# A change to a kernel

A Trainium2 kernel in Tile. Each change is traced through the code before it is run; then its result is given, and at the end why.

## The inputs

From the reference program:

~~~python
kernel_name = 'mk_flamingo_gated_d4_seqx_r8_de5c3e'
~~~

The reference program's inputs, by name, type and shape:

~~~text
x: float32 [32, 64, 256]
ctx_2048: float32 [32, 64, 256]
mask_BxSxS2_ff0: float32 [32, 64, 64]
g_xattn: float32 [4]
g_ffn: float32 [4]
L0_xattn_w: float32 [256]
L0_xattn_u: float32 [256]
L0_ffn_Wg: float32 [704, 256]
L0_ffn_Wu: float32 [704, 256]
L0_ffn_Wd: float32 [256, 704]
L0_ffn_Wr: float32 [8, 256]
L0_ffn_Ag: float32 [8, 16, 256]
L0_ffn_Bg: float32 [8, 704, 16]
L0_ffn_Au: float32 [8, 16, 256]
L0_ffn_Bu: float32 [8, 704, 16]
L0_ffn_Ad: float32 [8, 16, 704]
L0_ffn_Bd: float32 [8, 256, 16]
L1_ffn_w_gate_up: float32 [2048, 256]
L1_ffn_w_proj: float32 [256, 1024]
L2_xattn_wq: float32 [256, 256]
L2_xattn_bq: float32 [256]
L2_xattn_wk: float32 [256, 256]
L2_xattn_bk: float32 [256]
L2_xattn_wv: float32 [256, 256]
L2_xattn_bv: float32 [256]
L2_xattn_wo: float32 [256, 256]
L2_xattn_bo: float32 [256]
L2_ffn_gate_w: float32 [1024, 256]
L2_ffn_gate_b: float32 [1024]
L2_ffn_val_w: float32 [1024, 256]
L2_ffn_val_b: float32 [1024]
L2_ffn_out_w: float32 [256, 1024]
L2_ffn_out_b: float32 [256]
L3_xattn_Wq: float32 [64, 64]
L3_xattn_bq: float32 [64]
L3_xattn_Wk: float32 [64, 64]
L3_xattn_bk: float32 [64]
L3_xattn_Wv: float32 [64, 64]
L3_xattn_bv: float32 [64]
L3_xattn_Wo: float32 [64, 64]
L3_xattn_bo: float32 [64]
L3_ffn_W1: float32 [1024, 256]
L3_ffn_W2: float32 [256, 1024]
L3_ffn_W3: float32 [1024, 256]
~~~

## The kernel

This version passes the check below. Parts that the changes do not touch are left out, as marked.

~~~python
from contextlib import ExitStack
from types import SimpleNamespace
import numpy as np
import concourse.bass as bass
import concourse.tile as tile
from concourse import mybir
from concourse.masks import make_identity
F32 = mybir.dt.float32
BF16 = mybir.dt.bfloat16
F32R = mybir.dt.float32r
AF = mybir.ActivationFunctionType
ALU = mybir.AluOpType
AX = mybir.AxisListType
PSUM = bass.MemoryType.PSUM
P = 128
B, S, D = 32, 64, 256
TOK = B * S
NT = TOK // P
NEG = -1e38
MAGIC = 12582912.0
EPS32 = float(np.finfo(np.float32).eps)
DFF = 768
NF = DFF // P
HID = 1024
NH = HID // P
def _offsets(sizes):
    out, at = {}, 0
    for name, n in sizes:
        out[name] = (at, at + n)
        at += n
    return out, at
L0F, L0F_N = _offsets(
    [("wr", 16), ("ag", 256), ("au", 256), ("wg", 2 * DFF), ("wu", 2 * DFF), ("bg", DFF), ("bu", DFF),
     ("wd", NF * D), ("ad", NF * P), ("bd", D)]
)
# ... lines 36 to 39 left out
CONV_N = NTAP2 * 4 * P
L2X, L2X_N = _offsets([("wq", 512), ("wo", 512), ("wk", 512), ("wv", 512), ("mask", NT * S), ("bk", 2), ("bq", 2)])
ROWS, ROWS_N = _offsets([("bv", D), ("bo", D), ("gb", HID), ("vb", HID), ("ob", D)])
CON, CON_N = _offsets(
    [("cos", 256), ("sin", 256), ("had", P), ("pairs", P), ("half", 2), ("tri", 64), ("odd", 2)]
)
L3X, L3X_N = _offsets([("wq", 256), ("wk", 256), ("wv", 128), ("wo", 128), ("bias", 4), ("bo", 1), ("bv", 1)])
def _v(t, off, name):
    a, b = off[name]
    return t[:, a:b]
def _rsqrt(c, pool, v, tag, bufs=1):
    nc = c.nc
    n = v.shape[1]
    r = pool.tile([P, n], F32, tag=f"{tag}_r", name=f"{tag}_r", bufs=bufs)
    t = pool.tile([P, n], F32, tag=f"{tag}_t", name=f"{tag}_t", bufs=bufs)
    o = pool.tile([P, n], F32, tag=f"{tag}_o", name=f"{tag}_o", bufs=bufs)
# ... lines 56 to 62 left out
def _rsqrt_log(c, pool, v, tag, bufs=1):
    nc = c.nc
    n = v.shape[1]
    r = pool.tile([P, n], F32, tag=f"{tag}_r", name=f"{tag}_r", bufs=bufs)
    t = pool.tile([P, n], F32, tag=f"{tag}_t", name=f"{tag}_t", bufs=bufs)
    o = pool.tile([P, n], F32, tag=f"{tag}_o", name=f"{tag}_o", bufs=bufs)
    nc.scalar.activation(r, v, AF.Ln)
    nc.scalar.activation(r, r, AF.Exp, scale=-0.5)
# ... lines 71 to 75 left out
def _stats(c, pool, i0=0, n=NT, bufs=1, rsqrt=_rsqrt):
    nc = c.nc
    mv = pool.tile([P, n, 2], F32, tag="ln_mv", name="ln_mv", bufs=bufs)
    ve = pool.tile([P, n], F32, tag="ln_ve", name="ln_ve", bufs=bufs)
    for i in range(n):
        st = pool.tile([P, 6], F32, tag="ln_st", name="ln_st", bufs=4)
        nc.vector.bn_stats(st, c.x[:, i0 + i, :])
        nc.vector.bn_aggr(mv[:, i, :], st)
    nc.vector.tensor_scalar(ve, mv[:, :, 1], 1e-5, None, ALU.add)
    return mv, rsqrt(c, pool, ve, "ln", bufs), i0
def _norm(c, pool, ln, i, bufs=4):
    mv, rs, i0 = ln
    j = i - i0
    xn = pool.tile([P, D], F32, tag="xn", name="xn", bufs=bufs)
    c.nc.vector.tensor_scalar(xn, c.x[:, i, :], mv[:, j, 0:1], rs[:, j : j + 1], ALU.subtract, ALU.mult)
    return xn
def _normT(c, pool, ps, ln, g, tag="ps"):
    xns = [_norm(c, pool, ln, 4 * g + q) for q in range(4)]
    out = []
    for hf in range(2):
        pt = ps.tile([P, 512], F32, tag=tag, name="pt")
        for q in range(4):
            c.nc.tensor.transpose(pt[:, q * P : (q + 1) * P], xns[q][:, hf * P : (hf + 1) * P], c.ident)
        out.append(pt)
    return out
def _add_gated(c, i, y, gate):
    c.nc.vector.scalar_tensor_tensor(c.x[:, i, :], y, gate, c.x[:, i, :], ALU.mult, ALU.add)
def _add_gatedT(c, src, hf, q, gate):
    nc = c.nc
    pt = c.aux.tile([P, 4, P], F32, tag="a", name="py")
    for k in range(4):
        nc.tensor.transpose(pt[:, k, :], src[:, k * P : (k + 1) * P], c.ident)
    xs = c.x[:, 4 * q : 4 * q + 4, hf * P : (hf + 1) * P]
    nc.vector.scalar_tensor_tensor(xs, pt, gate, xs, ALU.mult, ALU.add)
def _steps(c, pool, am, n, least, tag):
    s = pool.tile([P, n], F32, tag=f"{tag}_s", name=f"{tag}_s", bufs=2)
    r = pool.tile([P, n], F32, tag=f"{tag}_rs", name=f"{tag}_rs", bufs=2)
    c.nc.vector.tensor_scalar(s, am, 1.0 / 127.0, least, ALU.mult, ALU.max)
    c.nc.vector.reciprocal(r, s)
    return s, r
def block0(c):
    nc = c.nc
    NB = 8
    T1 = S + 1
    with ExitStack() as es:
        cx = es.enter_context(c.tc.tile_pool(name="cx0", bufs=1, side="right"))
        ctx = cx.tile([P, 2, TOK], F32, tag="ctx", name="ctx")
        c.load_ctx(ctx, "ctxT")
        yield
        sm = es.enter_context(c.tc.tile_pool(name="sm0", bufs=1, side="right"))
        wk = es.enter_context(c.tc.tile_pool(name="wk0", bufs=1, side="right"))
        wu = c.wu
        uw = wk.tile([P, 2, 2], F32, tag="uw", name="uw")
# ... lines 129 to 131 left out
        for hf in range(2):
            w0 = wk.tile([P, NB, T1], F32, tag=f"w0{hf}", name=f"w0{hf}")
# ... lines 134 to 137 left out
        def flat(t):
            return t.rearrange("p b t -> p (b t)")
        def half(t, hf, kp):
# ... lines 141 to 143 left out
            o = wk.tile([P, NB, T1], F32, tag="o", name="o", bufs=2)
            d = wk.tile([P, NB, S], F32, tag="d", name="d")
            a2 = wk.tile([P, NB, T1], F32, tag="a2", name="a2")
            e2 = wk.tile([P, NB, T1], F32, tag="e2", name="e2")
            bv = wk.tile([P, NB, T1], F32, tag="bv", name="bv")
            a = wk.tile([P, NB, S], F32, tag="a", name="a")
            e = wk.tile([P, NB, S], F32, tag="e", name="e")
# ... lines 151 to 167 left out
            den = wk.tile([P, NB, S], F32, tag="d", name="den")
            nc.gpsimd.tensor_tensor(den, a, qq[:, :, :S], ALU.mult)
            yield
            y = wk.tile([P, NB, S], F32, tag="y", name="y", bufs=2)
# ... lines 172 to 184 left out
        late = None
        for t in range(4):
# ... lines 187 to 189 left out
            for hf, pt in enumerate(_normT(c, sm, c.aux, ln, t, "a")):
                kp = wk.tile([P, NB, T1], F32, tag=f"kp{hf}", name=f"kp{hf}")
# ... lines 192 to 206 left out
def block1(c):
# ... lines 208 to 217 left out
    E = 8
    with ExitStack() as es:
        sm = es.enter_context(c.tc.tile_pool(name="sm1", bufs=1))
        ps = es.enter_context(c.tc.tile_pool(name="ps1", bufs=6, space=PSUM))
        ph = c.aux
        hp = es.enter_context(c.tc.tile_pool(name="hp1", bufs=1))
        tp = es.enter_context(c.tc.tile_pool(name="tp1", bufs=2))
        def route(xf):
            n = 4
            sel = tp.tile([P, n, 4, E], F32, tag="sel", name="sel")
            pl = ph.tile([P, n, E], F32, tag="a", name="pl")
# ... lines 229 to 231 left out
            lg = sm.tile([P, n, E], F32, tag="lg", name="lg")
            nc.vector.tensor_copy(lg, pl)
            m = sm.tile([P, n], F32, tag="m", name="m")
            pr = sm.tile([P, n, E], F32, tag="pr", name="pr")
# ... lines 236 to 241 left out
            gt = sm.tile([P, n, E, E], F32, tag="gt", name="gt")
            eq = sm.tile([P, n, E, E], F32, tag="eq", name="eq")
            rank = sm.tile([P, n, E], F32, tag="rank", name="rank")
# ... lines 245 to 257 left out
        def head(t):
            xf = tp.tile([P, 2, 512], F32, tag="xf", name="xf")
# ... lines 260 to 263 left out
            mt = hp.tile([P, 4, 512], F32, tag="mt", name="mt", bufs=2)
            for q in range(4):
                ex = tp.tile([P, 4 * E, 16], F32, tag="ex", name="ex", bufs=1)
# ... lines 267 to 269 left out
                pm = ph.tile([P, 4, P], F32, tag="a", name="pm")
# ... lines 271 to 274 left out
            for n, wt in (("g", ag), ("u", au)):
                pz = ph.tile([P, 512], F32, tag="a", name="pz")
                for k in range(2):
                    nc.tensor.matmul(pz, wt[:, k, :], xf[:, k, :], start=k == 0, stop=k == 1)
                for s in range(2):
                    z[n, s] = hp.tile([P, 512], F32, tag=f"z{n}{s}", name=f"z{n}{s}", bufs=2)
# ... lines 281 to 284 left out
        for t in range(4):
            xf, mt, z = ready
            h = [hp.tile([P, NF, 512], F32, tag=f"h{s}", name=f"h{s}") for s in range(3)]
            for f in range(NF):
                fc = slice(f * P, (f + 1) * P)
                pg = ps.tile([P, 512], F32, tag="ps", name="pg")
                pu = ps.tile([P, 512], F32, tag="ps", name="pu")
# ... lines 292 to 295 left out
                gb = tp.tile([P, 512], F32, tag="gb", name="gb")
                ub = tp.tile([P, 512], F32, tag="ub", name="ub")
                sg = tp.tile([P, 512], F32, tag="sg", name="sg")
# ... lines 299 to 303 left out
                for s in range(2):
                    pg = ps.tile([P, 512], F32, tag="ps", name="pgs")
                    pu = ps.tile([P, 512], F32, tag="ps", name="pus")
                    nc.tensor.matmul(pg, bg[:, fc], z["g", s], start=True, stop=True)
                    nc.tensor.matmul(pu, bu[:, fc], z["u", s], start=True, stop=True)
                    gs = tp.tile([P, 512], F32, tag="gs", name="gs")
                    us = tp.tile([P, 512], F32, tag="us", name="us")
# ... lines 311 to 318 left out
            for s in range(2):
                pa = ps.tile([P, 512], F32, tag="ps", name="pa")
# ... lines 321 to 326 left out
            for q in range(4):
                po = ps.tile([P, D], F32, tag="ps", name="po")
# ... lines 329 to 334 left out
def block2(c, begin):
    nc = c.nc
    w = c.wb[:, :CONV_N].rearrange("p (m g o) -> p m g o", m=NTAP2, g=4)
    with ExitStack() as es:
        sm = es.enter_context(c.tc.tile_pool(name="sm2", bufs=1, side="right"))
        def window(pool):
            x2 = pool.tile([P, 4, 16, 48], F32, tag="x2", name="x2")
            nc.gpsimd.memset(x2[:, :, :, 0:16], 0.0)
            nc.gpsimd.memset(x2[S:, :, :, 47:48], 0.0)
            return x2
        def take(x2, q):
            ln = _stats(c, sm, 4 * q, 4)
            yield
            for hf, pt in enumerate(_normT(c, sm, c.aux, ln, q, "a")):
                for gp in range(2):
                    src = pt[gp * S : (gp + 1) * S, :].rearrange("p (b s r) -> p b s r", s=32, r=2)
                    to = x2[:, 2 * hf + gp, 8 * (q % 2) : 8 * (q % 2) + 8, :]
                    nc.scalar.copy(to[:S, :, 16:48], src[:, :, :, 1])
                    nc.vector.tensor_copy(to[S:, :, 15:47], src[:, :, :, 0])
            yield
# ... lines 355 to 358 left out
        tn = es.enter_context(c.tc.tile_pool(name="tn2", bufs=2, side="right"))
        ps = es.enter_context(c.tc.tile_pool(name="ps2", bufs=4, space=PSUM))
        x2s = [x2, window(tn)]
        casts, turns, waiting, nth = [], [], None, 0
        for n in range(2):
            for g in range(4):
# ... lines 365 to 371 left out
                if g % 2 == 0:
                    yT = tn.tile([P, 1024], F32, tag="yT", name="yT")
                pc = ps.tile([P, 512], F32, tag="ps", name="pc")
                for m in range(NTAP2):
                    nc.tensor.matmul(pc, w[:, m, g, :], x2s[n][:, g, :, m : m + 32], start=m == 0, stop=m == NTAP2 - 1)
                if waiting:
                    for q in range(2):
                        _add_gatedT(c, waiting[0][:, q * 512 : (q + 1) * 512], waiting[2], 2 * waiting[1] + q, c.gate[:, 1:2])
                    waiting = None
                rows = slice((g % 2) * S, (g % 2 + 1) * S)
# ... lines 382 to 392 left out
        for q in range(2):
            _add_gatedT(c, waiting[0][:, q * 512 : (q + 1) * 512], waiting[2], 2 * waiting[1] + q, c.gate[:, 1:2])
    yield third
def magnitudes3(c, pool, n):
    wb = pool.tile([P, 512], BF16, tag="t_wb", name="t_wb", bufs=4)
    ab = pool.tile([P, 512], BF16, tag="t_ab", name="t_ab", bufs=4)
    c.nc.gpsimd.tensor_copy(wb, c.wa[:, n * 512 : (n + 1) * 512])
    c.nc.scalar.activation(ab, wb, AF.Abs)
    return n, wb, ab
def ternary3(c, pool, n, wb, ab):
    nc = c.nc
    def bf(tag):
        return pool.tile([P, 512], BF16, tag=tag, name=tag)
    sc, c1, c2 = bf("t_sc"), bf("t_c1"), bf("t_c2")
    pm = c.aux.tile([P, 512], F32, tag="a", name="pm3")
# ... lines 408 to 415 left out
    nc.gpsimd.tensor_copy(c.w3[:, n * 512 : (n + 1) * 512], c1)
def _halves(c, hi, lo, src):
    c.nc.scalar.copy(hi, src)
    c.nc.vector.tensor_tensor(lo, src, hi.bitcast(F32), ALU.subtract)
def block3(c):
# ... lines 421 to 423 left out
    with ExitStack() as es:
        fp = es.enter_context(c.tc.tile_pool(name="fp3", bufs=2))
        def features(t):
            xh = fp.tile([P, 2, 512], F32R, tag="xh", name="xh")
            xl = fp.tile([P, 2, 512], F32R, tag="xl", name="xl")
            for hf, pt in enumerate(_normT(c, fp, c.aux, _stats(c, fp, 4 * t, 4, bufs=2), t, "a")):
                _halves(c, xh[:, hf, :], xl[:, hf, :], pt)
            return xh, xl
        xs = nxt = features(0)
        yield
        hp = es.enter_context(c.tc.tile_pool(name="hp3", bufs=2))
        pa = es.enter_context(c.tc.tile_pool(name="pa3", bufs=1, space=PSUM))
        ps = es.enter_context(c.tc.tile_pool(name="ps3", bufs=4, space=PSUM))
        for t in range(4):
            py = pa.tile([P, 2, 512], F32, tag="py", name="pyT")
            acc = hp.tile([P, 512], F32, tag="acc", name="acc")
            def project(f, hs):
                for hf in range(2):
                    for part, h in enumerate(hs):
                        nc.tensor.matmul(py[:, hf, :], wp[:, f, hf * P : (hf + 1) * P], h, start=f == part == 0, stop=f == NH - 1 and part == 1)
            before = []
            for f in range(NH):
                pg = ps.tile([P, 512], F32, tag="ps", name="pg")
                pu = ps.tile([P, 512], F32, tag="ps", name="pu")
# ... lines 448 to 451 left out
                sg = hp.tile([P, 512], F32, tag="sg", name="sg", bufs=3)
                h = hp.tile([P, 512], F32, tag="h", name="h", bufs=3)
                hh = hp.tile([P, 512], F32R, tag="hh", name="hh", bufs=4)
                hl = hp.tile([P, 512], F32R, tag="hl", name="hl", bufs=4)
# ... lines 456 to 460 left out
                else:
                    sq = hp.tile([P, 512], F32, tag="sq", name="sq", bufs=3)
# ... lines 463 to 473 left out
            pr = ps.tile([P, 4], F32, tag="ps", name="pr")
            for q in range(4):
                nc.tensor.matmul(pr[:, q : q + 1], acc[:, q * P : (q + 1) * P], c.ones[:, 0:1], start=True, stop=True)
            ms = hp.tile([P, 4], F32, tag="ms", name="ms")
# ... lines 478 to 480 left out
            y = hp.tile([P, 2, 512], F32, tag="y", name="y", bufs=1)
            nc.scalar.copy(y, py)
            for half in range(2):
                po = ps.tile([P, 2, D], F32, tag="ps", name="po")
# ... lines 485 to 492 left out
def quant_rows4(c, pool, ps, w, out, row=None):
    nc = c.nc
    am = pool.tile([P, 2], F32, tag="qw_am", name="qw_am")
    nc.vector.tensor_reduce(am, w, AX.X, ALU.max, apply_absolute_value=True)
    s, r = _steps(c, pool, am, 2, 1e-8, "qw")
    t = pool.tile([P, 2, D], F32, tag="qw_t", name="qw_t")
    q = pool.tile([P, 2, D], BF16, tag="qw_q", name="qw_q")
# ... lines 500 to 502 left out
    pt = ps.tile([P, 2, D], BF16, tag="a", name="pqw")
# ... lines 504 to 507 left out
    if row is not None:
        pw = ps.tile([P, D], F32, tag="a", name="psw")
        sb = pool.tile([P, 2, P], F32, tag="qw_sb", name="qw_sb")
# ... lines 511 to 515 left out
def _quantT(c, pool, ps, tag, x, r, n, unmagic, psum):
    nc = c.nc
    t = pool.tile([P, n * P], F32, tag=f"{tag}_t", name=f"{tag}_t")
    nc.vector.tensor_scalar(t, x, r, MAGIC, ALU.mult, ALU.add)
    def turned():
        qT = pool.tile([P, n, P], BF16, tag=f"{tag}_qT", name=f"{tag}_qT")
        for k in range(0, n, 4):
            m = min(n - k, 4)
            pt = ps.tile([P, 4, P], F32, tag=psum, name="pq")
            for j in range(m):
                nc.tensor.transpose(pt[:, j, :], t[:, (k + j) * P : (k + j + 1) * P], c.ident)
            nc.scalar.activation(qT[:, k : k + m, :], pt[:, :m, :], AF.Identity, bias=unmagic)
        return qT
    return turned
def weights4(c, sm, ps):
    nc = c.nc
    wq = _v(c.wb, L2X, "wq").rearrange("p (o d) -> p o d", o=2)
# ... lines 533 to 535 left out
    k.qwT = sm.tile([P, 2, D], BF16, tag="qwT", name="qwT")
    k.woT = sm.tile([P, 2, D], BF16, tag="woT", name="woT")
    k.orow = sm.tile([P, D], F32, tag="orow", name="orow")
    k.qcol = sm.tile([P, 2], F32, tag="qcol", name="qcol")
    k.bq = sm.tile([P, 2], F32, tag="bq", name="bq")
    k.bk = sm.tile([P, 2, 2], F32, tag="bk", name="bk")
    k.gbo = sm.tile([P, D], F32, tag="gbo", name="gbo")
    k.unmagic = sm.tile([P, 1], F32, tag="unmagic", name="unmagic")
    k.bv = sm.tile([P, P], F32, tag="bv", name="bv")
    nc.vector.memset(k.unmagic, -MAGIC)
    gate = c.gate[:, 2:3]
# ... lines 547 to 560 left out
def block4(c, kw):
    nc = c.nc
    H, HD = 16, 16
    wk = _v(c.wb, L2X, "wk").rearrange("p (k o) -> p k o", k=2)
    wv = _v(c.wb, L2X, "wv").rearrange("p (k o) -> p k o", k=2)
# ... lines 566 to 568 left out
    with ExitStack() as es:
        sm = es.enter_context(c.tc.tile_pool(name="sm4", bufs=1, side="right"))
        tp = es.enter_context(c.tc.tile_pool(name="tp4", bufs=2, side="right"))
        pa = c.aux
        pm = es.enter_context(c.tc.tile_pool(name="ps4b", bufs=1, space=PSUM, side="right"))
        po_ = es.enter_context(c.tc.tile_pool(name="ps4c", bufs=2, space=PSUM, side="right"))
        vblks = []
        for n in range(3):
            vb = sm.tile([P, 2, 8, 2, HD + 1], F32, tag=f"vb{n}", name=f"vb{n}")
# ... lines 578 to 581 left out
        def tile4(i):
# ... lines 583 to 587 left out
            am = tp.tile([P, 1], F32, tag="am", name="am")
# ... lines 589 to 592 left out
            pk = pa.tile([P, 2, P], F32, tag="a", name="pk")
# ... lines 594 to 596 left out
            kb = tp.tile([P, 2, 2, P], F32, tag="kb", name="kb")
# ... lines 598 to 602 left out
            pv = pa.tile([P, 2, P], F32, tag="a", name="pv")
# ... lines 604 to 616 left out
            pq = pa.tile([P, D], F32, tag="a", name="pqq")
            for k in range(2):
                nc.tensor.matmul(pq, xqT[:, k, :], kw.qwT[:, k, :], start=k == 0, stop=k == 1)
            q = tp.tile([P, D], F32, tag="q", name="q")
            nc.scalar.activation(q, pq, AF.Copy, scale=s)
            yield
            pt = pa.tile([P, 2, P], F32, tag="a", name="pqt")
            for o in range(2):
                nc.tensor.transpose(pt[:, o, :], q[:, o * P : (o + 1) * P], c.ident)
            qT = tp.tile([P, 2, P], F32, tag="qT", name="qT")
# ... lines 627 to 629 left out
            e = tp.tile([P, 4, 4, S], F32, tag="e", name="e", bufs=3)
            mk = mask[:, i, :].unsqueeze(1).unsqueeze(1).to_broadcast([P, 2, 4, S])
            for j0 in (0, 2):
                pc = pm.tile([P, 2, 512], F32, tag="pc", name="pc")
# ... lines 634 to 644 left out
            m = tp.tile([P, H], F32, tag="m", name="m")
# ... lines 646 to 650 left out
            aT = tp.tile([P, 8, P], F32, tag="aT", name="aT")
            for n in range(2):
                pt = po_.tile([P, 4, P], F32, tag="a", name="pat")
# ... lines 654 to 657 left out
            po = po_.tile([P, H, HD + 1], F32, tag="a", name="po")
# ... lines 659 to 664 left out
            rl = tp.tile([P, H], F32, tag="rl", name="rl")
            nc.vector.reciprocal(rl, po[:, :, HD])
            o = tp.tile([P, H, HD], F32, tag="o", name="o")
            nc.vector.tensor_tensor(o, po[:, :, :HD], rl.unsqueeze(2).to_broadcast([P, H, HD]), ALU.mult)
            of = o.rearrange("p h d -> p (h d)")
            am = tp.tile([P, 1], F32, tag="amo", name="amo")
# ... lines 671 to 676 left out
            py = po_.tile([P, D], F32, tag="a", name="py")
            for k in range(2):
                nc.tensor.matmul(py, oqT[:, k, :], kw.woT[:, k, :], start=k == 0, stop=k == 1)
            y = tp.tile([P, D], F32, tag="y", name="y")
# ... lines 681 to 683 left out
        tiles = {}
# ... lines 685 to 691 left out
def block5(c, kw):
# ... lines 693 to 695 left out
    with ExitStack() as es:
        sm = es.enter_context(c.tc.tile_pool(name="sm5", bufs=1))
        tp = es.enter_context(c.tc.tile_pool(name="tp5", bufs=2))
        ps = es.enter_context(c.tc.tile_pool(name="ps5", bufs=2, space=PSUM))
        c.ps5 = ps
        wT = {}
        am = sm.tile([P, 3], F32, tag="w_am", name="w_am")
        gw = sm.tile([P, 3], F32, tag="w_g", name="w_g")
        rw = sm.tile([P, 3], F32, tag="w_r", name="w_r")
# ... lines 705 to 707 left out
        pg = ps.tile([P, 3], F32, tag="ps", name="pgam")
# ... lines 709 to 711 left out
        for j, n in enumerate(names):
            raw = _v(c.wa, L2F, n)
            wT[n] = sm.tile([P, 2 * HID], BF16, tag=f"w_{n}", name=f"w_{n}")
# ... lines 715 to 722 left out
        wv = wT["val"].rearrange("p (k f) -> p k f", k=2)
        wo = wT["out"].rearrange("p (f d) -> p f d", d=D)
        gob = sm.tile([P, D], F32, tag="gob", name="gob")
        gwo = sm.tile([P, 1], F32, tag="gwo", name="gwo")
# ... lines 727 to 729 left out
        def tile5(i):
# ... lines 731 to 734 left out
            am = tp.tile([P, 1], F32, tag="am", name="am")
# ... lines 736 to 738 left out
            cg = tp.tile([P, 2], F32, tag="cg", name="cg")
# ... lines 740 to 743 left out
            g = tp.tile([P, HID], F32, tag="g", name="g")
            v = tp.tile([P, HID], F32, tag="v", name="v")
            for n in range(2):
                cols = slice(n * 512, (n + 1) * 512)
                for wt, to in ((wg, g), (wv, v)):
                    pm = ps.tile([P, 512], F32, tag="ps", name="pm")
# ... lines 750 to 763 left out
            am = tp.tile([P, 1], F32, tag="amh", name="amh")
# ... lines 765 to 767 left out
            co = tp.tile([P, 1], F32, tag="co", name="co")
# ... lines 769 to 772 left out
            po = ps.tile([P, D], F32, tag="ps", name="po")
# ... lines 774 to 777 left out
        tiles = {}
# ... lines 779 to 785 left out
def blocks45(c, kw, last):
    first, second = block4(c, kw), block5(c, kw)
    ready, pieces = False, 0
    for q, _ in enumerate(first):
        if not ready:
            if q >= 8 and q % 2 == 0:
                ready = next(second) == "ready"
        else:
            while pieces < 7 * (q - 40) / 10 + 1:
                next(second)
                pieces += 1
    others = last()
    for _ in second:
        next(others, None)
    for _ in others:
        pass
def block6(c):
    nc = c.nc
    HN, HC = 8, 8
    wq = _v(c.l3x, L3X, "wq").rearrange("p (r o) -> p r o", r=2)
    wk = _v(c.l3x, L3X, "wk").rearrange("p (r o) -> p r o", r=2)
    wv, wo = _v(c.l3x, L3X, "wv"), _v(c.l3x, L3X, "wo")
    bias = _v(c.l3x, L3X, "bias").rearrange("p (n r) -> p n r", n=2)
    pair = lambda t: t.unsqueeze(1).to_broadcast([P, 2, D])
    cos, sin = pair(_v(c.con, CON, "cos")), pair(_v(c.con, CON, "sin"))
    odd = _v(c.con, CON, "odd")
    scale = float(1.0 / np.sqrt(8.0))
    with ExitStack() as es:
        sm = es.enter_context(c.tc.tile_pool(name="sm6", bufs=1))
        tp = es.enter_context(c.tc.tile_pool(name="tp6", bufs=2))
        ps2 = es.enter_context(c.tc.tile_pool(name="ps6a", bufs=3, space=PSUM))
        ps1 = c.aux
        gbo = sm.tile([P, 1], F32, tag="gbo", name="gbo")
        pb = ps1.tile([P, 1], F32, tag="a", name="pb")
# ... lines 820 to 823 left out
        for n in range(3):
            if n < 2:
                mx = sm.tile([P, 2, 4, 32], F32, tag=f"mx{n}", name=f"mx{n}")
                nc.gpsimd.memset(mx.rearrange("p t j r -> p (t j r)"), 0.0)
                mxs.append(mx)
            va = sm.tile([P, 2, 2, HN, 32], F32, tag=f"va{n}", name=f"va{n}")
# ... lines 830 to 832 left out
        def start(i):
            if i % 4 == 0:
                c.ln6 = _stats(c, sm, i, 4, bufs=2, rsqrt=_rsqrt_log)
            xn = _norm(c, tp, c.ln6, i, bufs=2)
            ctx = c.ctx.rearrange("p k t -> p (k t)")[:, i * D : (i + 1) * D]
            def project(w, src):
                pp = ps2.tile([P, 2, 2, D], F32, tag="s2", name="pp")
                for r in range(2):
                    for n in range(2):
                        rows = slice(n * S, (n + 1) * S)
                        nc.tensor.matmul(pp[:, n, r, :], w[rows, r, :], src[rows, :], start=True, stop=True)
                return pp
            def rotated(pp, n):
                t = [tp.tile([P, 2, D], F32, tag=f"t{r}", name=f"t{r}") for r in range(2)]
                for r, f in enumerate((cos, sin)):
                    nc.vector.scalar_tensor_tensor(t[r], pp[:, :, r, :], bias[:, n, r : r + 1], f, ALU.add, ALU.mult)
                return t
            a = [SimpleNamespace(i=i, n=n, e={}, mx=mxs[n]) for n in range(2)]
            q = tp.tile([P, 2, D], F32, tag="q", name="q", bufs=3)
            t = rotated(project(wq, xn), 0)
            nc.gpsimd.tensor_tensor(q, t[0], t[1], ALU.add)
            for n in range(2):
                a[n].q = q[:, n]
            yield a
            t = rotated(project(wk, ctx), 1)
            k = tp.tile([P, 2, D], F32, tag="k", name="k")
            nc.gpsimd.tensor_tensor(k, t[0], t[1], ALU.add)
            kb = tp.tile([P, 2, 2, D], F32, tag="kb", name="kb", bufs=3)
            for h in range(2):
                nc.gpsimd.tensor_scalar(kb[:, :, h, :], k, odd[:, h : h + 1], None, ALU.mult)
            for n in range(2):
                a[n].k = kb[:, n]
            yield a
            pv = ps1.tile([P, 2, P], F32, tag="a", name="pv")
            for k in range(2):
                nc.tensor.matmul(pv[:, k, :], ctx[:, k * P : (k + 1) * P], wv, start=True, stop=True)
            va = vas[i % 3]
            o = tp.tile([P, 2, 2, S], F32, tag="o", name="o")
            for n in range(2):
                src = pv[:, :, n * S : (n + 1) * S].rearrange("p k (h d) -> p k h d", d=HC)
                nc.scalar.copy(va[:, n, :, :, :HC], src)
                a[n].v, a[n].o = va[:, n], o
            yield a
        def strip(j):
            return slice(32 * j, 32 * (j + 1))
        def peak(a, u):
            t, j0 = u // 2, 2 * (u % 2)
            pp = ps2.tile([P, 2, 2, D], F32, tag="s2", name="pp")
            for jj in range(2):
                rows = strip(j0 + jj)
                nc.tensor.matmul(pp[:, jj], a.q[rows, t * P : (t + 1) * P], a.k[rows], start=True, stop=True)
            return lambda: nc.vector.tensor_reduce(a.mx[:, t, j0 : j0 + 2, 16:18], pp, AX.X, ALU.max, negate=True)
        def shift(a):
            pt = ps1.tile([P, D], F32, tag="a", name="pt")
            for t in range(2):
                nc.tensor.transpose(pt[:, t * P : (t + 1) * P], a.mx[:, t].rearrange("p j r -> p (j r)"), c.ident)
            a.qs = tp.tile([P, D], F32, tag="qs", name="qs")
            nc.vector.tensor_tensor(a.qs, pt, a.q, ALU.add)
        def weigh(a, u):
            h, j0 = u // 2, 2 * ((u + 1) % 2)
            pp = ps2.tile([P, 2, 2, D], F32, tag="s2", name="pp")
            for k in range(2):
                for jj in range(2):
                    rows = strip(j0 + jj)
                    nc.tensor.matmul(pp[:, jj, k, :], a.k[rows, h, k * P : (k + 1) * P], a.qs[rows, :], start=True, stop=True)
            e = tp.tile([P, 2, 2, D], F32, tag="e", name="e", bufs=5)
            nc.scalar.activation(e, pp, AF.Exp, scale=scale)
            for jj in range(2):
                a.e[h, j0 + jj] = e[:, jj]
        def mix(a, h):
            if h == 0:
                a.po = ps1.tile([P, 2, D], F32, tag="a", name="po")
            for k in range(2):
                for j in range(4):
                    nc.tensor.matmul(a.po[strip(j), h, :], a.v[:, k, 2 * j + h, :], a.e[h, j][:, k, :], start=k == 0, stop=k == 1)
        def normalise(a):
            pn = ps1.tile([P, 2, HN, 32], F32, tag="a", name="pn")
            pnf = pn.rearrange("p t h r -> p t (h r)")
            for t in range(2):
                for h in range(2):
                    nc.tensor.transpose(pnf[:, t, h * P : (h + 1) * P], a.po_sb[:, h, t * P : (t + 1) * P], c.ident)
            rl = tp.tile([P, 2, HN], F32, tag="rl", name="rl")
            nc.vector.reciprocal(rl, pn[:, :, :, HC])
            o = a.o[:, :, a.n].rearrange("p t (h d) -> p t h d", d=HC)
            nc.vector.tensor_tensor(o, pn[:, :, :, :HC], rl.unsqueeze(3).to_broadcast([P, 2, HN, HC]), ALU.mult)
        def turn(a):
            pt = ps1.tile([P, D], F32, tag="a", name="pot")
            for t in range(2):
                nc.tensor.transpose(pt[:, t * P : (t + 1) * P], a.o[:, t].rearrange("p n d -> p (n d)"), c.ident)
            a.oT = tp.tile([P, D], F32, tag="oT", name="oT")
            nc.scalar.copy(a.oT, pt)
        def finish(a):
            py = ps1.tile([P, D], F32, tag="a", name="py")
            nc.tensor.matmul(py, wo, a.oT, start=True, stop=True)
            _add_gated(c, a.i, py, c.gate[:, 3:4])
            xi = c.x[:, a.i, :]
            nc.gpsimd.tensor_scalar(xi, xi, gbo, None, ALU.add)
        seqs = []
        for g in range(4 * B + 11):
# ... lines 932 to 935 left out
            if a := first(5):
                shift(a)
            largest = peak(at(0), g % 4) if at(0) else None
            if at(6):
                weigh(at(6), (g - 6) % 4)
            if largest:
                largest()
            if a := first(12):
                normalise(a)
            if (a := first(14)) and a.n:
                finish(a)
            if a := first(8):
                mix(a, 0)
            if a := first(10):
                mix(a, 1)
                a.po_sb = tp.tile([P, 2, D], F32, tag="po", name="po_sb")
                nc.scalar.copy(a.po_sb, a.po)
            if (a := first(13)) and a.n:
                turn(a)
            if g // 8 + 1 < B // 2 and g % 8 in (1, 3, 5):
# ... lines 956 to 958 left out
                if g % 8 == 5:
                    seqs += fresh
def weights7(c, pool, ps):
    nc = c.nc
    w2 = _v(c.wa, L3F, "w2").rearrange("p (f d) -> p f d", d=D)
    had = _v(c.con, CON, "had")
    ha = pool.tile([P, NH, D], F32, tag="ha", name="ha")
    hb = pool.tile([P, NH, D], F32, tag="hb", name="hb")
    c.w2h = hb
    for f in range(0, NH, 2):
        ph = ps.tile([P, 2, D], F32, tag="ps", name="ph")
        for k in range(2):
            nc.tensor.matmul(ph[:, k, :], had, w2[:, f + k, :], start=True, stop=True)
        nc.scalar.activation(ha[:, f : f + 2, :], ph, AF.Copy, scale=1.0 / 32.0)
        yield
    src, dst = ha, hb
    for h in (1, 2, 4):
        for lo in range(0, NH, 2 * h):
            x, y = (t.rearrange("p f d -> p (f d)") for t in (src[:, lo : lo + h, :], src[:, lo + h : lo + 2 * h, :]))
            p, m = (t.rearrange("p f d -> p (f d)") for t in (dst[:, lo : lo + h, :], dst[:, lo + h : lo + 2 * h, :]))
            nc.gpsimd.tensor_tensor(p, x, y, ALU.add)
            nc.gpsimd.tensor_tensor(m, x, y, ALU.subtract)
            yield
        src, dst = dst, src
def block7(c):
    nc = c.nc
    w1 = _v(c.wa, L3F, "w1").rearrange("p (k f) -> p k f", k=2)
    w3 = _v(c.wa, L3F, "w3").rearrange("p (k f) -> p k f", k=2)
    with ExitStack() as es:
        sm = es.enter_context(c.tc.tile_pool(name="sm7", bufs=1))
        hp = es.enter_context(c.tc.tile_pool(name="hp7", bufs=2))
        ps = es.enter_context(c.tc.tile_pool(name="ps7", bufs=6, space=PSUM))
        def features(t):
            xf = hp.tile([P, 2, 512], F32, tag="xf", name="xf")
            pts = _normT(c, hp, c.aux, _stats(c, sm, 4 * t, 4, bufs=2), t, "a")
            nc.scalar.copy(xf[:, 0, :], pts[0])
            nc.vector.tensor_copy(xf[:, 1, :], pts[1])
            return xf
        nxt = features(0)
        for t in range(4):
            xf = nxt
            h = hp.tile([P, NH, 512], F32, tag="h", name="h")
            for f in range(NH):
                fc = slice(f * P, (f + 1) * P)
                pg = ps.tile([P, 512], F32, tag="ps", name="pg")
                pu = ps.tile([P, 512], F32, tag="ps", name="pu")
                for p, wt in ((pg, w1), (pu, w3)):
                    for k in range(2):
                        nc.tensor.matmul(p, wt[:, k, fc], xf[:, k, :], start=k == 0, stop=k == 1)
                sg = hp.tile([P, 512], F32, tag="sg", name="sg", bufs=3)
                nc.scalar.activation(sg, pg, AF.Silu)
                nc.vector.tensor_tensor(h[:, f, :], pu, sg, ALU.mult)
                if f == 3 and t < 3:
                    nxt = features(t + 1)
            for q in range(4):
                i = 4 * t + q
                po = ps.tile([P, D], F32, tag="ps", name="po")
                for f in range(NH):
                    nc.tensor.matmul(po, h[:, f, q * P : (q + 1) * P], c.w2h[:, f, :], start=f == 0, stop=f == NH - 1)
                _add_gated(c, i, po, c.gate[:, 7:8])
                c.store(i)
def program(tc, a, out):
    nc = tc.nc
    with ExitStack() as es:
        one = es.enter_context(tc.tile_pool(name="one", bufs=1))
        wts = es.enter_context(tc.tile_pool(name="wts", bufs=1))
        c = SimpleNamespace(nc=nc, tc=tc)
        c.x = one.tile([P, NT, D], F32, tag="x", name="x")
        c.con = one.tile([P, CON_N], F32, tag="con", name="con")
        c.wu = one.tile([P, 4], F32, tag="wu", name="wu")
        c.gate = one.tile([P, 8], F32, tag="gate", name="gate")
        c.ident = one.tile([P, P], F32, tag="ident", name="ident")
        c.identb = one.tile([P, P], BF16, tag="identb", name="identb")
        c.pairsb = one.tile([P, P], BF16, tag="pairsb", name="pairsb")
        c.ones = one.tile([P, P], F32, tag="ones", name="ones")
# ... lines 1034 to 1041 left out
        def load_ctx(to, name):
            for k in range(2):
                nc.sync.dma_start(to[:, k, :], a[name][:, k, :])
        def load_wa(name, n):
            c.wa = wts.tile([P, L0F_N], F32, tag="wa", name="wa")
            h = n // 2
            nc.sync.dma_start(c.wa[:, :h], a[name][:, :h])
            nc.sync.dma_start(c.wa[:, h:n], a[name][:, h:])
        def load_wb(name, n):
            c.wb = c.late.tile([P, CONV_N], F32, tag="wb", name="wb")
            nc.sync.dma_start(c.wb[:, :n], a[name])
        def load_l2x():
            load_wb("l2x", L2X_N)
            c.rows = c.wb[:, L2X_N : L2X_N + ROWS_N]
            nc.sync.dma_start(c.rows, a["rows"].to_broadcast([P, ROWS_N]))
            c.l3x = c.wb[:, L2X_N + ROWS_N : L2X_N + ROWS_N + L3X_N]
            nc.sync.dma_start(c.l3x, a["l3x"])
# ... lines 1059 to 1065 left out
        c.aux = es.enter_context(tc.tile_pool(name="aux", bufs=2, space=PSUM))
        first, second = block0(c), block1(c)
        next(first)
        load_wa("l0f", L0F_N)
        pieces, conv = 0, None
        def begin():
            load_wa("l1f", L1F_N)
            wp = w3s.enter_context(tc.tile_pool(name="w3", bufs=1))
            c.w3 = wp.tile([P, L1F_N], F32R, tag="w3", name="w3")
            return block3(c)
        with ExitStack() as w3s:
            for k, _ in enumerate(second):
                while first and pieces < 25 + k:
                    pieces += 1
                    if next(first, True):
                        first = None
                        c.late = es.enter_context(tc.tile_pool(name="late", bufs=1, side="right"))
# ... lines 1083 to 1090 left out
            load_l2x()
            load_wa("l2f", L2F_N)
            c.keep = es.enter_context(tc.tile_pool(name="keep", bufs=1, side="right"))
            c.ctx = c.keep.tile([P, 2, TOK], F32, tag="ctx", name="ctx")
# ... lines 1095 to 1098 left out
        def last():
            c.ctx = c.keep.tile([P, 2, TOK], F32, tag="ctx", name="ctx")
            load_ctx(c.ctx, "ctxN")
            had = es.enter_context(tc.tile_pool(name="had", bufs=1, side="right"))
            return weights7(c, had, c.ps5)
        blocks45(c, kw, last)
        block6(c)
        block7(c)
def _chunks(w):
    n = w.shape[0] // P
    return w.reshape(n, P, w.shape[1]).transpose(1, 0, 2).reshape(P, -1)
def _wide(w, axis):
    pad = [(0, 0), (0, 0)]
    pad[axis] = (0, DFF - w.shape[axis])
    return np.pad(w, pad)
# ... lines 1114 to 1138 left out
def _rotary_weights(w, b):
    wt = np.zeros((2, 64, 2, 4, 32), np.float32)
    bt = np.zeros((4, 32, 2), np.float32)
    rows, bias = w.reshape(4, 2, 8, 64), b.reshape(4, 2, 8)
    for r, order in enumerate((np.arange(8), (np.arange(8) + 4) % 8)):
        wt[:, :, r, :, :16] = rows[:, :, order, :].reshape(4, 16, 64).transpose(2, 0, 1)
        bt[:, :16, r] = bias[:, :, order].reshape(4, 16)
    return wt.reshape(P, 256), bt
def _apart(w):
    out = np.zeros((2, 64, 2, 64), np.float32)
    for n in range(2):
        out[n, :, n, :] = w
    return out.reshape(P, P)
def _layout(i):
    x = i["x"].reshape(TOK, D)
    ctx = i["ctx_2048"]
# ... lines 1155 to 1182 left out
    wq, bq = _rotary_weights(i["L3_xattn_Wq"], i["L3_xattn_bq"])
    wk, bk = _rotary_weights(i["L3_xattn_Wk"], i["L3_xattn_bk"])
# ... lines 1185 to 1194 left out
def kernel(**inputs):
    import concourse.bacc as bacc
    from concourse.bass_utils import run_bass_kernel_spmd
    arrays = _layout({n: np.asarray(v) for n, v in inputs.items()})
    nc = bacc.Bacc("TRN2", target_bir_lowering=False, num_devices=1)
    aps = {n: nc.dram_tensor(f"in_{n}", v.shape, mybir.dt.from_np(v.dtype), kind="ExternalInput").ap() for n, v in arrays.items()}
    out = nc.dram_tensor("out_0", (TOK, D), F32, kind="ExternalOutput").ap()
    with tile.TileContext(nc) as tc:
        program(tc, aps, out)
    r = run_bass_kernel_spmd(nc, [{f"in_{n}": v for n, v in arrays.items()}], core_ids=[0])
    return r.results[0]["out_0"].reshape(B, S, D)
~~~

## The check

Each version is built for the chip and then run in the instruction-level simulator with its race detector on. The run must end, and the outputs must be finite and agree with the reference within bounds. A version can fail by a data race, a semaphore race, a deadlock, NaN or inf, wrong values, a read of memory that it has not written, or a refusal by the build. The simulator fills memory that was never written with NaN and refuses most reads of bytes that still belong to an earlier tile. Tile gives a tile its slot at its first write; tiles of one tag take their slots in the order in which the code first writes them, while other ready work may be reordered; a deadlock over slots is found when the kernel is built.

## Change 1, to the kernel above

~~~diff
--- before.py
+++ after.py
@@ -799,7 +799,7 @@
         next(others, None)
     for _ in others:
         pass
-def block6(c):
+def block6(c, ahead):
     nc = c.nc
     HN, HC = 8, 8
     wq = _v(c.l3x, L3X, "wq").rearrange("p (r o) -> p r o", r=2)
@@ -833,45 +833,41 @@
         def start(i):
             if i % 4 == 0:
                 c.ln6 = _stats(c, sm, i, 4, bufs=2, rsqrt=_rsqrt_log)
-            xn = _norm(c, tp, c.ln6, i, bufs=2)
+            mv, rs, i0 = c.ln6
+            xn = tp.tile([P, D], F32, tag="xn", name="xn")
+            nc.gpsimd.tensor_scalar(xn, c.x[:, i, :], mv[:, i - i0, 0:1], rs[:, i - i0 : i - i0 + 1], ALU.subtract, ALU.mult)
             ctx = c.ctx.rearrange("p k t -> p (k t)")[:, i * D : (i + 1) * D]
-            def project(w, src):
-                pp = ps2.tile([P, 2, 2, D], F32, tag="s2", name="pp")
-                for r in range(2):
-                    for n in range(2):
-                        rows = slice(n * S, (n + 1) * S)
-                        nc.tensor.matmul(pp[:, n, r, :], w[rows, r, :], src[rows, :], start=True, stop=True)
-                return pp
-            def rotated(pp, n):
-                t = [tp.tile([P, 2, D], F32, tag=f"t{r}", name=f"t{r}") for r in range(2)]
-                for r, f in enumerate((cos, sin)):
-                    nc.vector.scalar_tensor_tensor(t[r], pp[:, :, r, :], bias[:, n, r : r + 1], f, ALU.add, ALU.mult)
+            def project(w, src, n, r):
+                pp = ps1.tile([P, 2, D], F32, tag="a", name="pp")
+                for m in range(2):
+                    rows = slice(m * S, (m + 1) * S)
+                    nc.tensor.matmul(pp[:, m, :], w[rows, r, :], src[rows, :], start=True, stop=True)
+                t = tp.tile([P, 2, D], F32, tag=f"t{r}", name=f"t{r}")
+                nc.vector.scalar_tensor_tensor(t, pp, bias[:, n, r : r + 1], (cos, sin)[r], ALU.add, ALU.mult)
                 return t
             a = [SimpleNamespace(i=i, n=n, e={}, mx=mxs[n]) for n in range(2)]
-            q = tp.tile([P, 2, D], F32, tag="q", name="q", bufs=3)
-            t = rotated(project(wq, xn), 0)
-            nc.gpsimd.tensor_tensor(q, t[0], t[1], ALU.add)
-            for n in range(2):
-                a[n].q = q[:, n]
+            t0 = project(wk, ctx, 1, 0)
             yield a
-            t = rotated(project(wk, ctx), 1)
+            t1 = project(wk, ctx, 1, 1)
             k = tp.tile([P, 2, D], F32, tag="k", name="k")
-            nc.gpsimd.tensor_tensor(k, t[0], t[1], ALU.add)
+            nc.gpsimd.tensor_tensor(k, t0, t1, ALU.add)
             kb = tp.tile([P, 2, 2, D], F32, tag="kb", name="kb", bufs=3)
             for h in range(2):
                 nc.gpsimd.tensor_scalar(kb[:, :, h, :], k, odd[:, h : h + 1], None, ALU.mult)
-            for n in range(2):
-                a[n].k = kb[:, n]
+            yield a
+            t = [project(wq, xn, 0, r) for r in range(2)]
+            q = tp.tile([P, 2, D], F32, tag="q", name="q", bufs=3)
+            nc.gpsimd.tensor_tensor(q, t[0], t[1], ALU.add)
             yield a
             pv = ps1.tile([P, 2, P], F32, tag="a", name="pv")
-            for k in range(2):
-                nc.tensor.matmul(pv[:, k, :], ctx[:, k * P : (k + 1) * P], wv, start=True, stop=True)
+            for j in range(2):
+                nc.tensor.matmul(pv[:, j, :], ctx[:, j * P : (j + 1) * P], wv, start=True, stop=True)
             va = vas[i % 3]
             o = tp.tile([P, 2, 2, S], F32, tag="o", name="o")
             for n in range(2):
                 src = pv[:, :, n * S : (n + 1) * S].rearrange("p k (h d) -> p k h d", d=HC)
                 nc.scalar.copy(va[:, n, :, :, :HC], src)
-                a[n].v, a[n].o = va[:, n], o
+                a[n].q, a[n].k, a[n].v, a[n].o = q[:, n], kb[:, n], va[:, n], o
             yield a
         def strip(j):
             return slice(32 * j, 32 * (j + 1))
@@ -881,7 +877,7 @@
             for jj in range(2):
                 rows = strip(j0 + jj)
                 nc.tensor.matmul(pp[:, jj], a.q[rows, t * P : (t + 1) * P], a.k[rows], start=True, stop=True)
-            return lambda: nc.vector.tensor_reduce(a.mx[:, t, j0 : j0 + 2, 16:18], pp, AX.X, ALU.max, negate=True)
+            nc.vector.tensor_reduce(a.mx[:, t, j0 : j0 + 2, 16:18], pp, AX.X, ALU.max, negate=True)
         def shift(a):
             pt = ps1.tile([P, D], F32, tag="a", name="pt")
             for t in range(2):
@@ -900,17 +896,19 @@
             for jj in range(2):
                 a.e[h, j0 + jj] = e[:, jj]
         def mix(a, h):
-            if h == 0:
-                a.po = ps1.tile([P, 2, D], F32, tag="a", name="po")
+            po = ps1.tile([P, D], F32, tag="a", name="po")
             for k in range(2):
                 for j in range(4):
-                    nc.tensor.matmul(a.po[strip(j), h, :], a.v[:, k, 2 * j + h, :], a.e[h, j][:, k, :], start=k == 0, stop=k == 1)
+                    nc.tensor.matmul(po[strip(j), :], a.v[:, k, 2 * j + h, :], a.e[h, j][:, k, :], start=k == 0, stop=k == 1)
+            if h == 0:
+                a.po = tp.tile([P, 2, D], F32, tag="po", name="po_sb")
+            nc.scalar.copy(a.po[:, h, :], po)
         def normalise(a):
             pn = ps1.tile([P, 2, HN, 32], F32, tag="a", name="pn")
             pnf = pn.rearrange("p t h r -> p t (h r)")
             for t in range(2):
                 for h in range(2):
-                    nc.tensor.transpose(pnf[:, t, h * P : (h + 1) * P], a.po_sb[:, h, t * P : (t + 1) * P], c.ident)
+                    nc.tensor.transpose(pnf[:, t, h * P : (h + 1) * P], a.po[:, h, t * P : (t + 1) * P], c.ident)
             rl = tp.tile([P, 2, HN], F32, tag="rl", name="rl")
             nc.vector.reciprocal(rl, pn[:, :, :, HC])
             o = a.o[:, :, a.n].rearrange("p t (h d) -> p t h d", d=HC)
@@ -924,40 +922,39 @@
         def finish(a):
             py = ps1.tile([P, D], F32, tag="a", name="py")
             nc.tensor.matmul(py, wo, a.oT, start=True, stop=True)
-            _add_gated(c, a.i, py, c.gate[:, 3:4])
-            xi = c.x[:, a.i, :]
-            nc.gpsimd.tensor_scalar(xi, xi, gbo, None, ALU.add)
+            y = tp.tile([P, D], F32, tag="y", name="y")
+            nc.scalar.activation(y, py, AF.Identity, bias=gbo, scale=c.gate[:, 3:4])
+            nc.gpsimd.tensor_tensor(c.x[:, a.i, :], c.x[:, a.i, :], y, ALU.add)
         seqs = []
-        for g in range(4 * B + 11):
+        for g in range(4 * B + 15):
             at = lambda back: seqs[(g - back) // 4] if g >= back and (g - back) // 4 < B else None
             first = lambda back: at(back) if (g - back) % 4 == 0 else None
             if g == 0:
                 seqs += list(start(0))[-1]
-            if a := first(5):
-                shift(a)
-            largest = peak(at(0), g % 4) if at(0) else None
             if at(6):
                 weigh(at(6), (g - 6) % 4)
-            if largest:
-                largest()
-            if a := first(12):
-                normalise(a)
-            if (a := first(14)) and a.n:
-                finish(a)
+            if at(0):
+                peak(at(0), g % 4)
             if a := first(8):
                 mix(a, 0)
             if a := first(10):
                 mix(a, 1)
-                a.po_sb = tp.tile([P, 2, D], F32, tag="po", name="po_sb")
-                nc.scalar.copy(a.po_sb, a.po)
+            if a := first(4):
+                shift(a)
+            if a := first(11):
+                normalise(a)
             if (a := first(13)) and a.n:
                 turn(a)
-            if g // 8 + 1 < B // 2 and g % 8 in (1, 3, 5):
+            if (a := first(14)) and a.n:
+                finish(a)
+            if g // 8 + 1 < B // 2 and g % 2:
                 if g % 8 == 1:
                     parts = start(g // 8 + 1)
                 fresh = next(parts)
-                if g % 8 == 5:
+                if g % 8 == 7:
                     seqs += fresh
+            if g == 4 * B + 2:
+                ahead()
 def weights7(c, pool, ps):
     nc = c.nc
     w2 = _v(c.wa, L3F, "w2").rearrange("p (f d) -> p f d", d=D)
@@ -985,16 +982,17 @@
     w1 = _v(c.wa, L3F, "w1").rearrange("p (k f) -> p k f", k=2)
     w3 = _v(c.wa, L3F, "w3").rearrange("p (k f) -> p k f", k=2)
     with ExitStack() as es:
-        sm = es.enter_context(c.tc.tile_pool(name="sm7", bufs=1))
-        hp = es.enter_context(c.tc.tile_pool(name="hp7", bufs=2))
-        ps = es.enter_context(c.tc.tile_pool(name="ps7", bufs=6, space=PSUM))
+        sm = es.enter_context(c.tc.tile_pool(name="sm7", bufs=1, side="right"))
         def features(t):
-            xf = hp.tile([P, 2, 512], F32, tag="xf", name="xf")
-            pts = _normT(c, hp, c.aux, _stats(c, sm, 4 * t, 4, bufs=2), t, "a")
+            xf = sm.tile([P, 2, 512], F32, tag="xf", name="xf", bufs=2)
+            pts = _normT(c, sm, c.aux, _stats(c, sm, 4 * t, 4, bufs=2), t, "a")
             nc.scalar.copy(xf[:, 0, :], pts[0])
             nc.vector.tensor_copy(xf[:, 1, :], pts[1])
             return xf
         nxt = features(0)
+        yield
+        hp = es.enter_context(c.tc.tile_pool(name="hp7", bufs=2))
+        ps = es.enter_context(c.tc.tile_pool(name="ps7", bufs=6, space=PSUM))
         for t in range(4):
             xf = nxt
             h = hp.tile([P, NH, 512], F32, tag="h", name="h")
@@ -1021,7 +1019,6 @@
     nc = tc.nc
     with ExitStack() as es:
         one = es.enter_context(tc.tile_pool(name="one", bufs=1))
-        wts = es.enter_context(tc.tile_pool(name="wts", bufs=1))
         c = SimpleNamespace(nc=nc, tc=tc)
         c.x = one.tile([P, NT, D], F32, tag="x", name="x")
         c.con = one.tile([P, CON_N], F32, tag="con", name="con")
@@ -1043,15 +1040,15 @@
             for k in range(2):
                 nc.sync.dma_start(to[:, k, :], a[name][:, k, :])
         def load_wa(name, n):
-            c.wa = wts.tile([P, L0F_N], F32, tag="wa", name="wa")
+            c.wa = c.wts.tile([P, n], F32, tag="wa", name="wa")
             h = n // 2
             nc.sync.dma_start(c.wa[:, :h], a[name][:, :h])
             nc.sync.dma_start(c.wa[:, h:n], a[name][:, h:])
-        def load_wb(name, n):
-            c.wb = c.late.tile([P, CONV_N], F32, tag="wb", name="wb")
+        def load_wb(name, n, more=0):
+            c.wb = c.late.tile([P, n + more], F32, tag="wb", name="wb")
             nc.sync.dma_start(c.wb[:, :n], a[name])
         def load_l2x():
-            load_wb("l2x", L2X_N)
+            load_wb("l2x", L2X_N, ROWS_N + L3X_N)
             c.rows = c.wb[:, L2X_N : L2X_N + ROWS_N]
             nc.sync.dma_start(c.rows, a["rows"].to_broadcast([P, ROWS_N]))
             c.l3x = c.wb[:, L2X_N + ROWS_N : L2X_N + ROWS_N + L3X_N]
@@ -1066,9 +1063,13 @@
         c.aux = es.enter_context(tc.tile_pool(name="aux", bufs=2, space=PSUM))
         first, second = block0(c), block1(c)
         next(first)
+        early, conv_w = ExitStack(), ExitStack()
+        c.wts = early.enter_context(tc.tile_pool(name="wts0", bufs=1))
         load_wa("l0f", L0F_N)
         pieces, conv = 0, None
         def begin():
+            early.close()
+            c.wts = es.enter_context(tc.tile_pool(name="wts", bufs=1))
             load_wa("l1f", L1F_N)
             wp = w3s.enter_context(tc.tile_pool(name="w3", bufs=1))
             c.w3 = wp.tile([P, L1F_N], F32R, tag="w3", name="w3")
@@ -1079,7 +1080,7 @@
                     pieces += 1
                     if next(first, True):
                         first = None
-                        c.late = es.enter_context(tc.tile_pool(name="late", bufs=1, side="right"))
+                        c.late = conv_w.enter_context(tc.tile_pool(name="late0", bufs=1, side="right"))
                         load_wb("conv", CONV_N)
                 at = k - 3 * (3 * NF + 1)
                 if at == 6:
@@ -1088,6 +1089,8 @@
                     next(conv)
             third = next(conv)
             next(conv, None)
+            conv_w.close()
+            c.late = es.enter_context(tc.tile_pool(name="late", bufs=1, side="right"))
             load_l2x()
             load_wa("l2f", L2F_N)
             c.keep = es.enter_context(tc.tile_pool(name="keep", bufs=1, side="right"))
@@ -1102,8 +1105,9 @@
             had = es.enter_context(tc.tile_pool(name="had", bufs=1, side="right"))
             return weights7(c, had, c.ps5)
         blocks45(c, kw, last)
-        block6(c)
-        block7(c)
+        seventh = block7(c)
+        block6(c, lambda: next(seventh))
+        next(seventh, None)
 def _chunks(w):
     n = w.shape[0] // P
     return w.reshape(n, P, w.shape[1]).transpose(1, 0, 2).reshape(P, -1)
~~~

### Trace

1. The hunks, in order.
- `block6` gains the parameter `ahead`.
- `start`: `xn` moves to GpSimd. `project` now takes one `r` and writes `pp` of shape `[P, 2, D]` in `ps1` (pool `aux`, tag "a") instead of `[P, 2, 2, D]` in `ps2`. There are four yields instead of three, and `q, k, v, o` are bound at the end.
- `peak`: the reduce is issued at once.
- `mix`: one `[P, D]` PSUM tile per `h`, copied into SBUF `a.po[:, h, :]` (tag "po").
- `normalise` reads `a.po`.
- `finish`: a ScalarE Identity into the new tile `y`, then a GpSimd add into `c.x`.
- Loop: `4 * B + 15` trips, `shift` at 4, `normalise` at 11, `start` advanced on odd `g`, `ahead()` at `g == 130`.
- `block7` becomes a generator. `sm7` moves to the right side and holds `xf`, `xn` and the statistics. `hp7` and `ps7` open after the yield.
- `program`: `wts` splits into `wts0` and `wts`, `late` into `late0` and `late`. `wa` and `wb` are sized per load. `block7` starts inside `block6`.

2. GpSimd `xn`. The operands `c.x`, `mv` and `rs` are all SBUF fp32, and the two pointer scalars share a dtype. `i - i0` equals the `j` of `_norm`. `_stats` writes `mv` and `rs` at `i % 4 == 0`, before this read, and Tile draws the dependency.

3. PSUM layout of the new `pp`. `[P, 2, 256]` fp32 is 2 × 1024 = 2048 bytes per partition, exactly one bank.
- `m = 0` writes bytes 0..1023 and `m = 1` writes bytes 1024..2047, both over all 128 partitions, since `w[rows, r, :]` has 128 columns.
- The old tile `[P, 2, 2, D]` was 4096 bytes. `pp[:, n, r, :]` started at byte `n * 2048 + r * 1024`, so `n = 0` filled the first bank and `n = 1` the second.

4. Which part of the array each matmul uses. The line is `nc.tensor.matmul(pp[:, m, :], w[rows, r, :], src[rows, :], start=True, stop=True)` with `rows = slice(m * S, (m + 1) * S)`.
- `m = 0` reads partitions 0..63 and `m = 1` reads 64..127, each with K = 64.
- The Trainium skill, "TensorE: Matmul & The Clock Gate", states that the row tile position follows the start partition of the operands and that matmuls in distinct row groups run concurrently.
- These two are therefore different row tiles, at 0 and at 64.

5. Do two row tiles write one bank at once? By step 3 both outputs lie in the same bank and in all four quadrants.
- The Trainium skill, "PSUM — Partial Sum Buffer", states that different row tiles may not access one bank at the same time, that software must synchronise them, and that such a pair raises the collision error. Disjoint columns do not help.
- The two matmuls are neighbours on TensorE with no instruction between them. They write disjoint bytes and neither reads the other's output, so no data dependency joins them.
- Tile serialises same-bank pairs of two engines, but it gives two TensorE instructions queue order only. Queue order does not keep row tiles from overlapping.
- The old code put each `n` in its own bank, and `peak` and `weigh` still put each strip `jj` in its own bank through `pp[:, jj]`.
- The first occurrence is `project(wk, ctx, 1, 0)` in `start(0)` at `g == 0`. It repeats four times for each of the 16 tiles. This is a bank conflict that no printed line orders.

6. `mix`. `po[strip(j), :]` uses four column tiles on disjoint quadrants, all with K = 128 from partition 0.
- `start=k == 0` clears only the bits of that strip's quadrant, so `k = 1` accumulates on each strip.
- All 128 partitions are written before `nc.scalar.copy(a.po[:, h, :], po)`.
- For sequence s, `h = 0` is written at g = 4s+8, `h = 1` at 4s+10, and `normalise` reads at 4s+11. The next "po" tile is first written at 4s+12, with two slots.

7. Schedule, for sequence s.
- `peak` runs at g = 4s..4s+3 and `shift` at 4s+4, so `mx` is complete. `mxs[n]` is rewritten by sequence s+2 from 4s+8.
- `weigh` runs at 4s+6..4s+9. u = 0 and 1 give `e[0, 2..3]` and `e[0, 0..1]`, ready before `mix(a, 0)` at 4s+8. u = 2 and 3 end at 4s+9, before `mix(a, 1)` at 4s+10.
- Tag "e" has five slots. Tile number 5 is written at g = 11, and tile 0 was released at g = 8.
- For s = 31, `finish` falls at g = 138, inside `range(143)`.

8. `start` as a generator. It is advanced at `g % 8` = 1, 3, 5, 7, which matches the four yields. `seqs += fresh` at g = 7 precedes `at(0)` at g = 8, which needs `seqs[2]`. The last tile, 15, starts at g = 113.

9. Slots for tile i, with base b = 8i.
- "o" (2 slots) is first written by `normalise` at b+11 and last read by `turn` at b+4+13 = b+17. Tile i+2 first writes at b+27.
- "kb" (3 slots) is written at b−5 and last read at b+13. Tile i+3 writes at b+19.
- "q" is written at b−3 and last read by `shift` at b+8.
- `vas[i % 3]` is written at b−1, last read at b+14, and rewritten at b+23.
- Every "a" tile in `block6` has its reader inside the same function, so two slots form no cycle.

10. `finish`. The old result was x + gate·py + gbo. The new one is `y = gate * py + gbo`, added to x, which is the same sum up to rounding. ScalarE may read PSUM, and GpSimd touches only SBUF here.

11. `ahead()` at g = 130. `features(0)` reads `c.x` tiles 0..3, and tile 3 finished at g = 4·7+14 = 42. `_normT` holds two "a" tiles, both copied out straight after. `ps7` opens only after `ps6a` closes, so the banks total 2+6 in both phases.

12. Pools and space. `wb` at `L2X_N + ROWS_N + L3X_N` covers the three slices in `load_l2x` exactly. `sm7` adds about 8 KiB for `xf` and 4 KiB for `xn` during `block6`, while `wa` and `wb` shrink. The total cannot be formed, and the lines that place `begin()` against the last reader of `wts0` and against `conv_w.close()` are left out.

13. Weighing. Steps 2 and 6 to 11 closed on printed lines, and step 12 rests on omitted ones. The one fault traced to the end is step 5, which is present on every schedule and is met at the first `project` of `block6`. A refusal over space or pool order would come earlier, at the build, but no printed line shows one. The forecast is a PSUM bank conflict between the two row-tile matmuls into the one-bank `pp`.

Verdict before the run: it fails with a data race (chance of passing: 10 in 100).

### Result

The version failed with a data race.

~~~text
PsumBankConflict: PSUM bank conflict (core 0): PE WRITE(pp_7679) and the earlier PE WRITE(pp_7679) both use PSUM bank 0, partitions 0-31, and nothing orders them: the earlier instruction is PE instruction #2817 and engine PE is only synchronized with PE instructions through #2787. PSUM collision: two Tensor Engine matmuls from different row tiles (stationary operands at SBUF partitions 0 and 64, tiling mode 64x128) write the same PSUM bank quadrant (partitions 0-127 and 0-127) without ordering. The PE array runs different row tiles of one tiling mode concurrently; on trn2 this is NRT error 1004 (PSUM_COLLISION) at 4 or more fp32 columns per matmul and silently wrong sums at 1-2 columns.
Prior Instruction I-7680 :  PE Matmult wait:S[DMAHW0_49]>=64 out=[dt.float32@pp_7679_set:[[512, 128], [1, 256]]] in=[dt.float32@ctx_7417_set:[[4096, 64], [1, 256]], dt.float32@wb_2854_set+6148:[[6666, 64], [1, 128]]] start_tensor_calc=True stop_tensor_calc=True tile_size=(64, 128) tile_position=(0, 0) 
Current Instruction I-7681 :  PE Matmult out=[dt.float32@pp_7679_set+256:[[512, 128], [1, 256]]] in=[dt.float32@ctx_7417_set+262144:[[4096, 64], [1, 256]], dt.float32@wb_2854_set+432772:[[6666, 64], [1, 128]]] start_tensor_calc=True stop_tensor_calc=True tile_size=(64, 128) tile_position=(64, 0) 
~~~

## Trying a fix

Step 5 found this: pp_7679 is the one-bank `pp`, I-7680 and I-7681 are its `m = 0` and `m = 1` matmuls at tile positions (0, 0) and (64, 0). A repair can give each `m` its own bank; `ps2` slots already hold two, while `aux` cannot grow within eight.

~~~diff
--- before.py
+++ after.py
@@ -839,10 +839,10 @@
             ctx = c.ctx.rearrange("p k t -> p (k t)")[:, i * D : (i + 1) * D]
             def project(w, src, n, r):
-                pp = ps1.tile([P, 2, D], F32, tag="a", name="pp")
+                pp = ps2.tile([P, 2, 2, D], F32, tag="s2", name="pp")
                 for m in range(2):
                     rows = slice(m * S, (m + 1) * S)
-                    nc.tensor.matmul(pp[:, m, :], w[rows, r, :], src[rows, :], start=True, stop=True)
+                    nc.tensor.matmul(pp[:, m, 0, :], w[rows, r, :], src[rows, :], start=True, stop=True)
                 t = tp.tile([P, 2, D], F32, tag=f"t{r}", name=f"t{r}")
-                nc.vector.scalar_tensor_tensor(t, pp, bias[:, n, r : r + 1], (cos, sin)[r], ALU.add, ALU.mult)
+                nc.vector.scalar_tensor_tensor(t, pp[:, :, 0, :], bias[:, n, r : r + 1], (cos, sin)[r], ALU.add, ALU.mult)
                 return t
             a = [SimpleNamespace(i=i, n=n, e={}, mx=mxs[n]) for n in range(2)]
~~~

The outputs now start 2048 bytes apart, so the two row tiles write different banks. The reader takes only the written halves. PSUM stays at two `aux` banks plus six for `ps2`, and every "s2" tile is read inside its own function, so no slot cycle is visible. The main risk is a later fault that this early stop hid, in the new pool order or in `block7` starting early; the build at least reached the simulator. Chance of passing: 87 in 100.

The patched version passed the check.

The pass confirms that one bank per `m` cures the fault, and that no further fault the check can see lay behind it; the patched version was not run on a chip. No ordering is added. Given up is the change's one-bank `pp` in `aux`: projections again share the three `ps2` slots with `peak` and `weigh`, and half of each bank stays unused. The one-`r` `project` and the four yields stay. No other printed place needs the mend.

## Why change 1 failed

The deciding rule comes from the Trainium skill, "PSUM — Partial Sum Buffer": different row tiles may not use one bank at once, and software must synchronise them. The original loop was protected by layout: in `[P, 2, 2, D]`, `pp[:, n, r, :]` gave each row tile its own bank.

A chip would be harmed: at 256 columns per matmul the skill page gives error 1004 (not run on a chip).

The trace in hindsight. Step 5 decided it, on the bank arithmetic of step 3 and the row positions of step 4, and these three hold.

Step 12 rested on left-out lines. The failing version already reached the simulator, so the build raised no refusal over space, pool order or slots, and the patched version built as well. It ran to the end with the GpSimd `xn`, `mix`, `normalise`, `finish`, the four-yield schedule, `ahead()` and the pool split as the change made them. This bears out the outcome of steps 2 and 6 to 11 in the simulator, as a whole and not piece by piece. The slot count of step 9 for tag "a" now applies without `pp`, which takes an "s2" slot in the patched version. The trace named no second fault, and none appeared.

To carry over, when a change shrinks or re-indexes a PSUM tile that is filled by matmuls whose operands start at different partitions, compute the byte offset of each output and check that two row tiles of one tiling mode never write the same quadrant of a 2048-byte bank without ordering.
